# A change to a kernel

A Trainium2 kernel in raw Bass. Each change is traced through the code before it is run; then its result is given, and at the end why.

## The inputs

The reference program's inputs, by name, type and shape:

~~~text
L0_attn_hidden_states: float32 [2, 512, 512]
L0_attn_qkv_w: float32 [512, 1536]
L0_attn_qkv_b: float32 [1536]
L0_attn_out_w: float32 [512, 512]
L0_attn_out_b: float32 [512]
L0_ffn_W_gate: float32 [1376, 512]
L0_ffn_W_up: float32 [1376, 512]
L0_ffn_W_down: float32 [512, 1376]
L1_attn_Win: float32 [64, 512]
L1_attn_bin: float32 [64]
L1_attn_ln1_w: float32 [4, 64]
L1_attn_ln1_b: float32 [4, 64]
L1_attn_phz_re: float32 [4, 64]
L1_attn_phz_im: float32 [4, 64]
L1_attn_lc_re: float32 [4, 64]
L1_attn_lc_im: float32 [4, 64]
L1_attn_sc_lin: float32 [4, 64]
L1_attn_ln2_w: float32 [4, 64]
L1_attn_ln2_b: float32 [4, 64]
L1_attn_W1: float32 [4, 256, 64]
L1_attn_b1: float32 [4, 256]
L1_attn_W2: float32 [4, 64, 256]
L1_attn_b2: float32 [4, 64]
L1_attn_lnl_w: float32 [64]
L1_attn_lnl_b: float32 [64]
L1_attn_Wout: float32 [512, 64]
L1_attn_bout: float32 [512]
L1_ffn_w_gate: float32 [8, 170, 64]
L1_ffn_w_up: float32 [8, 170, 64]
L1_ffn_w_down: float32 [8, 64, 170]
~~~

## The kernel

This version passes the check below. Parts that the changes do not touch are left out, as marked.

~~~python
import numpy as np
import concourse.bass as bass
from concourse import mybir
f32 = mybir.dt.float32
f32r = mybir.dt.float32r
bf16 = mybir.dt.bfloat16
ALU = mybir.AluOpType
ACT = mybir.ActivationFunctionType
AX = mybir.AxisListType
P = 128
B, S, E, H = 2, 512, 512, 32
D = E // H
NT = S // P
KC = E // P
FC = 11
GROUPS = 8
PAIRS = 16
# ... lines 18 to 32 left out
S_BANKS = [[(0, 3, 0)], [(0, 2, 0), (0, 0, 384)], [(0, 1, 0), (1, 1, 256)], [(1, 3, 0)], [(1, 2, 0), (1, 0, 384)]]
T_BANKS = [[(0, 0, 0), (0, 0, 1), (0, 0, 2), (0, 0, 3)], [(0, 1, 1), (0, 1, 2), (0, 1, 3), (0, 3, 3)],
# ... lines 35 to 42 stand in the diff
    if kt == 2:
        return 2 * 512 + 256 * hh
    return (3 * hh + (kt > 0)) * 512 + (384 if kt == 3 else 0)
def triple_slot(k):
    return k * 5 * PAIRS // TRIPLES
# ... lines 48 to 51 left out
def down_in(s):
    f = s - (5 * PAIRS + 1)
    return f if 0 <= f < FC else None
def score_in(s):
    return (s // 5, s % 5) if s < 5 * PAIRS else None
def turn_in(s):
    j = s // 5 - 1
    return (j, s % 5) if 0 <= j < PAIRS else None
def stack_in(s):
    j, i = s // 5, s % 5
    return (j // 2 + 1, i) if j % 2 == 1 and i < 4 and j // 2 + 1 < GROUPS else None
def pv_in(s):
    j, i = s // 5, s % 5
# ... lines 65 to 75 stand in the diff
        if ctx_in(s) is not None:
            at["ctx", ctx_in(s)] = len(at)
        if stack_in(s):
# ... lines 79 to 86 stand in the diff
assert TURNS % 2 == 0
U_QKV, U_FFN, U_DOWN, U_OUT = 0, 12, 12 + 2 * FC, 12 + 3 * FC
UNITS = U_OUT + KC
RAW, SPLIT = 4, 5
W_GATE, W_UP, W_DOWN = range(3)
FLAT = OCT * H8 * C1 // P
HCOLS = FC * P
# ... lines 94 to 126 left out
    return seq
# ... lines 128 to 138 stand in the diff
        if offset is None:
            offset = at[0]
            at[0] += (size + 31) // 32 * 32
        return nc.alloc_sbuf_tensor_at(name, shape, dt, offset=BASE + offset)
# ... lines 143 to 151 left out
    out_bias = sb("out_bias", [P, E], f32)
# ... lines 153 to 164 left out
    X = sb("X", [P, NT, E], f32)
# ... lines 166 to 172 left out
    CN = sb("CN", [P, NT, E], f32)
    o_stack = at[0]
# ... lines 175 to 178 left out
    o_pt = at[0]
# ... lines 180 to 189 left out
    sS = sb("sS", [P, 512], f32)
# ... lines 191 to 194 left out
    rstd = sb("rstd", [P, NT], f32)
# ... lines 196 to 203 stand in the diff
    hsh = [sb(f"hsh{n}", [P, S], f32r, offset=o_stack + 4096 * n) for n in range(2)]
    hsl = [sb(f"hsl{n}", [P, S], f32r, offset=o_stack + 4096 * n + 2048) for n in range(2)]
    CTh = sb("CTh", [P, KC, S], f32r, offset=o_p)
    CTl = sb("CTl", [P, KC, S], f32r, offset=o_p + 8192)
# ... lines 208 to 213 left out
    TU = sb("TU", [P, KC, HCOLS], f32r, offset=o_qk + 22528)
    TD = sb("TD", [P, FC, E], f32r, offset=o_h)
    H1 = sb("H1", [P, FC, S], f32, offset=o_pt)
    w1T = sb("w1T", [P, DEPTH, F1], f32, offset=o_pt + 22528)
    w2T = sb("w2T", [P, DEPTH, 2, C1], f32, offset=o_pt + 22528 + 4096)
# ... lines 219 to 224 left out
    woT = sb("woT", [P, E], f32, offset=o_bias)
    bout = sb("bout", [P, E], f32, offset=o_bias + 2048)
    sel = sb("sel", [8, NT, P], f32, offset=o_bias + 4096)
# ... lines 228 to 230 left out
    xn_last = sb("xn_last", [P, NT, E], f32, offset=o_work)
# ... lines 232 to 238 left out
    winH = sb("winH", [P, KC, 192], f32r, offset=o_h + 3072)
# ... lines 240 to 246 stand in the diff
    tr = [bank(f"tr{n}") for n in range(2)]
# ... lines 248 to 254 stand in the diff
    t1, ab1 = st_, wk12b
# ... lines 256 to 261 left out
    x2_stored = sem("x2_stored")
    raw_in = [sem(f"raw_in{n}") for n in range(RAW)]
    hi_done = sem("hi_done")
    unit_ready = sem("unit_ready")
# ... lines 266 to 272 left out
    turned = sem("turned")
    tr_free = [sem(f"tr_free{n}") for n in range(2)]
# ... lines 275 to 292 left out
    ct_hi = sem("ct_hi")
    o_ready = sem("o_ready")
    s_out = sem("s_out")
    dtanh = sem("dtanh")
    comb = sem("comb")
# ... lines 298 to 307 left out
    small1_in = sem("small1_in")
    x20_in = sem("x20_in")
    xb_in = sem("xb_in")
    arranged = sem("arranged")
    out_used = sem("out_used")
# ... lines 313 to 316 left out
    tu_in = sem("tu_in")
# ... lines 318 to 355 left out
    s1_free = sem("s1_free")
# ... lines 357 to 363 stand in the diff
    def block_of(w, i, k, rows, width):
        return (0 if SIGN[i, k] > 0 else P * FLAT) + (i ^ k) * rows * width
    def arrangement():
        out = []
        for w in (W_GATE, W_UP, W_DOWN):
            rows, width = (C1, H8) if w != W_DOWN else (H8, C1)
            pitch = OCT * width if w == W_DOWN else HCOLS
            for i in range(OCT):
                for k in range(0, OCT, 2):
                    o0, o1 = (block_of(w, i, k + x, rows, width) for x in range(2))
                    src = bass.AP(tensor=tern_d[w].tensor, offset=o0, ap=[[width, rows], [o1 - o0, 2], [1, width]])
                    dst = bass.AP(tensor=arr_d[w].tensor, offset=i * rows * pitch + k * width,
# ... lines 376 to 388 left out
    def unit_free(n):
# ... lines 390 to 392 left out
        if u < U_DOWN:
            return f_ready, FU * b + 12 + u - U_FFN + 1
        if u < U_OUT:
            return down_used, FC * b + u - U_DOWN + 1
        return out_used, KC * b + u - U_OUT + 1
    def hi_by_act(n):
# ... lines 399 to 408 stand in the diff
        @block.sync
        def _(sp):
            for dst, src in ((ident[:, :], A["ident"]), (rope[:, :, :, :], A["rope"]),
                             (tb[:, 0:2 * P], A["mask"])):
                sp.dma_start(dst, src).then_inc(const_in, 16)
            sp.dma_start(qkv_bias[:, :], qkvb_d.partition_broadcast(P)).then_inc(const_in, 16)
            sp.dma_start(out_bias[:, :], outb_d.partition_broadcast(P)).then_inc(const_in, 16)
            copies = list(ARRANGE)
            sp.dma_start(X[:, :, :], x_d[0].rearrange("t p e -> p t e")).then_inc(x_in, 16)
            for b in range(B):
                for u in range(UNITS):
                    n = b * UNITS + u
                    if n >= RAW:
                        sp.wait_ge(unit_ready, n - RAW + 1)
                    sp.dma_start(raw[n % RAW][:, :], w_d[u]).then_inc(raw_in[n % RAW], 16)
                    if b == 0 and u == RAW - 1:
                        for w in range(3):
                            sp.dma_start(wc[w][:, :], A["tern_w"][w]).then_inc(wc_in, 16)
                        for dst, src in ((centre_m[:, :], A["centre"]), (seq_mean[:, :], A["seq_mean"]), (vec[:, :], A["vec"]),
                                         (b1v[:, :], A["b1v"])):
                            sp.dma_start(dst, src).then_inc(small_in, 16)
                    if b == 0 and U_FFN + 4 <= u < U_DOWN:
                        if u == U_FFN + 4:
                            sp.wait_ge(tern_stored, 96)
                        for _ in range(6):
                            if copies:
                                sp.dma_start(*copies.pop(0)).then_inc(arranged, 16)
                    if b == 1 and u == 8:
                        sp.wait_ge(comb, 3 * NT)
                        sp.dma_start(x2_d[0].rearrange("t p e -> p t e"), X[:, :, :]).then_inc(x2_stored, 16)
                    if b == 1 and u == U_FFN:
                        sp.wait_ge(x2_stored, 16)
# ... lines 441 to 451 stand in the diff
                b, i = divmod(t, NT)
                sp.wait_ge(fin, 3 * (t + 1))
                sp.dma_start(out[b, i], X2[b][:, i, :]).then_inc(out_stored, 16)
            sp.wait_ge(out_stored, 16 * B * NT)
        @block.gpsimd
        def _(pool):
            nc.gpsimd.memset(half[:, :], -0.5).then_inc(ones_set, 1)
            nc.gpsimd.memset(V[:, :, :], 1.0).then_inc(ones_set, 1)
            def split(n):
                if not hi_by_act(n):
                    pool.wait_ge(raw_in[n % RAW], 16 * (n // RAW + 1))
                    if n >= SPLIT:
                        pool.wait_ge(*unit_free(n - SPLIT))
                    nc.gpsimd.tensor_scalar(Wh[n % SPLIT][:, :], raw[n % RAW][:, :], 1.0, 0.0, ALU.mult, ALU.add).then_inc(hi_done, 1)
                pool.wait_ge(hi_done, n + 1)
                nc.gpsimd.tensor_tensor(Wl[n % SPLIT][:, :], raw[n % RAW][:, :], F32(Wh[n % SPLIT][:, :]),
                                        ALU.subtract).then_inc(unit_ready, 1)
# ... lines 469 to 478 left out
            def stack(b, g):
                for t in range(2):
# ... lines 481 to 487 stand in the diff
                    nc.gpsimd.tensor_scalar(hi, src, 1.0, 0.0, ALU.mult, ALU.add).then_inc(ts_hi, 1)
                    pool.wait_ge(ts_hi, n + 1)
                    nc.gpsimd.tensor_tensor(lo, src, F32(hi), ALU.subtract).then_inc(ts_ready, 1)
            def polar():
                mult, add, sub = ALU.mult, ALU.add, ALU.subtract
# ... lines 493 to 517 left out
            def norm_rstd(k):
                pool.wait_ge(mv_ready, NT * (k + 1))
                nc.gpsimd.tensor_scalar(vep[:, :], mv[:, :, 1], EPS, 1.0, ALU.add, ALU.mult).then_inc(eps_added, 1)
                pool.wait_ge(eps_added, k + 1)
                nc.gpsimd.tensor_tensor(rstd[:, :], vep[:, :], half[:, 0:NT], ALU.pow).then_inc(rstd_ready, 1)
            pool.wait_ge(ones_set, 2)
            norm_rstd(0)
            for b in range(B):
                u0 = UNITS * b
# ... lines 527 to 534 left out
                stack(b, 0)
                done = 13
                for j in range(PAIRS):
                    if j % 2 == 0 and j // 2 + 1 < GROUPS:
                        stack(b, j // 2 + 1)
                    upto = min(U_DOWN, U_FFN + (2 * FC * (j + 2) + PAIRS - 1) // PAIRS)
                    for n in range(done, upto):
# ... lines 542 to 554 stand in the diff
                    pool.wait_ge(h_ready1, 1 + 2 * (l - 2) + 1)
                nc.gpsimd.tensor_scalar(TAB[l % 2][:, :, 0], ph[:, 4:6, l], 1.0, 0.0, mult, add).then_inc(tab_step, 1)
            def table_double(l, e):
# ... lines 558 to 561 left out
                nc.gpsimd.tensor_scalar(tabB[:, :, 0:m], T[:, :, 0:m], T[:, 1, m - 1:m], 1.0, mult, mult).then_inc(tab_step, 1)
# ... lines 563 to 569 stand in the diff
            pool.wait_ge(wout_in, 16)
            nc.gpsimd.tensor_scalar(winH[:, :, :], winR[:, :, :], 1.0, 0.0, mult, add).then_inc(win_hi, 1)
# ... lines 572 to 576 left out
            for n_step, step in enumerate(STEPS1):
# ... lines 578 to 591 left out
                elif step[0] == "var":
# ... lines 593 to 595 left out
                elif step[0] == "centre" and step[1] % 2 == 1 and step[1] // 2 + 2 < DEPTH:
                    l = step[1] // 2 + 2
                    todo += [(l, -1)] + [(l, e) for e in range(9)]
# ... lines 599 to 605 stand in the diff
                    m = nc.tensor.transpose(tr[n % 2][:, c * P:(c + 1) * P], src, ident[:, :])
                m.then_inc(turned, 1)
            def passes(acc, lh, ll, rh, rl, first, last):
                nc.tensor.matmul(acc, lh, rh, start=first, stop=False)
                nc.tensor.matmul(acc, ll, rh, start=False, stop=False)
                return nc.tensor.matmul(acc, lh, rl, start=False, stop=last)
            def unit(b, u):
                n = UNITS * b + u
                return Wh[n % SPLIT], Wl[n % SPLIT]
            def stack_turn(b, g, i):
                t, p = divmod(i, 2)
                pe.wait_ge(ts_ready, 2 * (GROUPS * b + g) + t + 1)
# ... lines 618 to 626 left out
            nc.tensor.matmul(cx[:, 0:3], V[:, 0, 0:P], asum[:, :], start=True, stop=True).then_inc(tot_ready, 1)
            def norm_turn(k):
                pe.wait_ge(xn_ready, NT * (k + 1))
                for kc in range(KC):
                    n = norm_use(k, kc)
                    if n >= 2:
                        pe.wait_ge(tr_free[n % 2], n // 2)
                    for t in range(NT):
                        m = nc.tensor.transpose(tr[n % 2][:, t * P:(t + 1) * P], NORM[k][1][:, t, kc * P:(kc + 1) * P], ident[:, :])
                    m.then_inc(turned, 1)
            norm_turn(0)
            for b in range(B):
                f0 = FU * b
                for t in range(3):
                    for i in range(NT):
                        n = 4 * t + i
                        if n >= 2:
                            pe.wait_ge(f_free, f0 + n - 1)
# ... lines 645 to 661 stand in the diff
                    if score_in(s):
                        j, i = score_in(s)
# ... lines 664 to 671 stand in the diff
                        if n >= 3:
# ... lines 673 to 677 left out
                    if ctx_in(s) is not None:
                        g = ctx_in(s)
                        pe.wait_ge(cu_ready, GROUPS * b + g + 1)
                        turn(b, ("ctx", g), [CU[:, t * P:(t + 1) * P] for t in range(NT)])
                    for triple in triples_in(s):
                        w, kc = divmod(triple, KC)
                        if kc == 0:
                            pe.wait_ge(unit_ready, UNITS * b + U_FFN + w + 1)
                            pe.wait_ge(f_free, f0 + 12 + w - 1)
                        wh, wl = unit(b, U_FFN + w)
                        c = slice(kc * P, (kc + 1) * P)
                        m = passes(fb[w % 2][:, :], wh[:, c], wl[:, c], XNh[:, kc, :], XNl[:, kc, :], kc == 0, kc == KC - 1)
                        if kc == KC - 1:
                            m.then_inc(f_ready, 1)
                    if score_in(s) and s % 5 == 2:
                        pe.wait_ge(s_half, PAIRS * b + j + 1)
# ... lines 694 to 699 stand in the diff
                        pe.wait_ge(unit_ready, UNITS * b + U_DOWN + f + 1)
                        if f == 0:
                            pe.wait_ge(s_free, 5 * PAIRS * (b + 1))
                            pe.wait_ge(f_free, f0 + FU)
                        wh, wl = unit(b, U_DOWN + f)
                        for t in range(NT):
# ... lines 706 to 711 stand in the diff
                        turn(b, ("p", j, i), [PR[j % 2][:, hh, p_off(qt) + kt * P:p_off(qt) + kt * P + P] for hh, kt, qt in T_BANKS[i]])
                    if pv_in(s) and pv_in(s)[1] < NT:
                        g, kt = pv_in(s)
                        gp = PAIRS * b + 2 * g
                        if kt == 0:
                            for x in range(5):
                                pe.wait_ge(*copied(b, ("p", 2 * g + 1, x)))
                            pe.wait_ge(f_free, f0 + 12)
                            if GROUPS * b + g:
                                pe.wait_ge(cu_ready, GROUPS * b + g)
                        for h in range(4):
                            c = t_col(h % 2, kt)
                            m = nc.tensor.matmul(cx[32 * h:32 * h + 32, kt * P:S], V[:, kt, (4 * g + h) * 32:(4 * g + h + 1) * 32],
                                                 PT[(gp + h // 2) % 3][:, c:c + S - kt * P], start=kt == 0, stop=kt == NT - 1,
# ... lines 726 to 756 stand in the diff
                    if u >= 2:
                        pe.wait_ge(g1_free, u - 1)
# ... lines 759 to 765 stand in the diff
                        for x in range(2):
                            last = norm_use(B + b, 2 + x)
                            pe.wait_ge(tr_free[last % 2], last // 2 + 1)
                T, (xh, xl) = (TG, TU)[mm], XN1[b]
                for kc in range(2 * halfway, 2 * halfway + 2):
                    lhs = T[:, kc, f * P:(f + 1) * P]
                    nc.tensor.matmul(fb[mm][:, :], lhs, xh[:, kc, :], start=kc == 0, stop=False)
# ... lines 773 to 787 left out
            for step in STEPS1:
                kind = step[0]
                if kind == "item":
                    it = step[2]
                    if it[0] == "hid":
                        hidden_item(step[1], *it[1:])
# ... lines 794 to 799 stand in the diff
                    pe.wait_ge(comb, 3 * NT * B)
                    for x in range(2):
                        last = norm_use(3, 2 + x)
                        pe.wait_ge(tr_free[last % 2], last // 2 + 1)
                    for b in range(B):
                        cols = slice(64 * (1 - b), 64 * (1 - b) + P)
# ... lines 806 to 820 left out
                elif kind == "rsT":
                    q = step[1]
                    pe.wait_ge(rs_ready, q + 1)
                    nc.tensor.transpose(tr[1][0:8, P:2 * P], rs1[:, :], ident[:, :]).then_inc(rst_ready, 1)
                elif kind == "spread":
                    q = step[1]
                    pe.wait_ge(rt_ready, q + 1)
                    if q == 0:
                        pe.wait_ge(small1_in, 80)
# ... lines 830 to 855 left out
            for t in range(B * NT):
# ... lines 857 to 859 left out
                rows = slice(64 * b, 64 * b + 64)
                nc.tensor.matmul(sc[t % 2][:, :], y2[rows, i * P:(i + 1) * P], woT[rows, :], start=True, stop=True).then_inc(s1_free, 1)
        @block.scalar
        def _(act):
            def copy_out(n, dst):
                act.wait_ge(turned, n + 1)
# ... lines 866 to 872 stand in the diff
                    act.dma_start(F32(T[:, kc, :]), arr_d[w][kc * P:(kc + 1) * P, :]).then_inc(done, 16)
# ... lines 874 to 876 left out
            def norm_hi(k):
                for kc in range(KC):
                    copy_out(norm_use(k, kc), NORM[k][2][0][:, kc, :]).then_inc(xh_ready, 1)
            def split_hi(n):
                act.wait_ge(raw_in[n % RAW], 16 * (n // RAW + 1))
                if n >= SPLIT:
                    act.wait_ge(*unit_free(n - SPLIT))
                act.wait_ge(hi_done, n)
                nc.scalar.activation(Wh[n % SPLIT][:, :], raw[n % RAW][:, :], ACT.Copy).then_inc(hi_done, 1)
            norm_hi(0)
            split_hi(0)
            for b in range(B):
# ... lines 889 to 892 left out
                if b == 0:
                    act.wait_ge(tern_ready, 6)
                    for w in range(3):
                        for x, src in enumerate((wp[w], wm[w])):
                            act.dma_start(tern_d[w][x].rearrange("(p n) -> p n", p=P), F32(src[:, :])).then_inc(tern_stored, 16)
                    act.wait_ge(tern_stored, 96)
                for s in range(SLOTS):
                    if score_in(s):
# ... lines 901 to 907 stand in the diff
                            e = nc.scalar.activation(PR[j % 2][:, hh, p_off(qt):p_off(qt) + w], sc[n % 3][:, c:c + w], ACT.Exp,
                                                     bias=nm[:, j % 2, S_COL[i] + x:S_COL[i] + x + 1], scale=-1.0)
                        e.then_inc(s_free, 1)
                    for w in ffn_units_after(s):
                        if w % 2 == 0:
# ... lines 913 to 917 left out
                                act.wait_ge(mask_ready, 2)
# ... lines 919 to 926 stand in the diff
                        nc.scalar.activation(hsh[f % 2][:, :], HT[:, f, :], ACT.Copy).then_inc(hs_hi, 1)
                    for u in range(U_DOWN, UNITS):
                        if s == DOWN_HI[u - U_DOWN]:
                            split_hi(UNITS * b + u)
                    if turn_in(s) and turn_in(s)[1] in T_BY_ACT:
                        j, i = turn_in(s)
# ... lines 933 to 966 stand in the diff
                    if x == 0:
                        act.wait_ge(*hidden(b, 2 * FC - 2))
# ... lines 969 to 983 stand in the diff
                    _, n, it = step
                    if it[0] == "hid" and it[3] == 0 and it[4] == 1:
# ... lines 986 to 991 left out
                        nc.scalar.activation(t1[:, :], fb[0][:, :], ACT.Tanh, scale=scales[:, 0:1]).then_inc(t1_ready, 1)
# ... lines 993 to 1009 left out
                elif kind == "turn":
                    act.wait_ge(out_used, KC * B)
# ... lines 1012 to 1017 left out
                elif kind == "rsT":
                    q = step[1]
                    act.wait_ge(rst_ready, q + 1)
                    nc.scalar.activation(rT[:, :], tr[1][0:8, P:2 * P], ACT.Copy).then_inc(rt_ready, 1)
# ... lines 1022 to 1040 left out
        def _(dve):
            def minus_hi(n, dst, hi):
# ... lines 1043 to 1049 stand in the diff
            nc.vector.tensor_copy(maskL[:, :], tb[:, 0:P]).then_inc(mask_ready, 1)
            nc.vector.tensor_copy(maskR[:, :], tb[:, P:2 * P]).then_inc(mask_ready, 1)
            def norm_stats(k):
                if k in (1, 2):
                    dve.wait_ge(xb_in, 16 * k)
                elif k == 0:
                    dve.wait_ge(x_in, 16)
                if k:
                    dve.wait_ge(xn_ready, NT * k)
                for t in range(NT):
                    nc.vector.bn_stats(stat[:, t, :], NORM[k][0][:, t, :]).then_inc(stats, 1)
                for t in range(NT):
                    dve.wait_ge(stats, NT * k + t + 1)
                    nc.vector.bn_aggr(mv[:, t, :], stat[:, t, :]).then_inc(mv_ready, 1)
            def norm_rows(k):
                dve.wait_ge(mv_ready, NT * (k + 1))
                dve.wait_ge(rstd_ready, k + 1)
                for t in range(NT):
                    nc.vector.tensor_scalar(NORM[k][1][:, t, :], NORM[k][0][:, t, :], mv[:, t, 0:1], rstd[:, t:t + 1],
                                            ALU.subtract, ALU.mult).then_inc(xn_ready, 1)
            def norm_lo(k):
                for kc in range(KC):
                    dve.wait_ge(xh_ready, KC * k + kc + 1)
                    minus_hi(norm_use(k, kc), NORM[k][2][1][:, kc, :], NORM[k][2][0][:, kc, :])
# ... lines 1074 to 1076 left out
            for b in range(B):
                if b == 0:
                    dve.wait_ge(tot_ready, 1)
                    mean = 1.0 / (OCT * H8 * C1)
                    nc.vector.tensor_scalar(theta[:, 0, :], cx[:, 0:3], mean, 0.5, ALU.mult, ALU.mult).then_inc(theta_ready, 1)
                    nc.vector.tensor_scalar(theta[:, 1, :], cx[:, 0:3], mean, -0.5, ALU.mult, ALU.mult).then_inc(theta_ready, 1)
# ... lines 1083 to 1087 left out
                for t in range(3):
                    for i in range(NT):
# ... lines 1090 to 1099 left out
                        if t == 2:
                            if b == 0 and i == 0:
                                dve.wait_ge(ones_set, 2)
                            nc.vector.tensor_tensor(V[:, i, :].rearrange("p (h c) -> p h c", c=32)[:, :, 0:D],
                                                    acc.rearrange("p (h d) -> p h d", d=D), bias.rearrange("p (h d) -> p h d", d=D),
                                                    ALU.add).then_inc(f_free, 1)
# ... lines 1106 to 1108 left out
                        nc.vector.tensor_tensor(rx[r % 2][:, :], acc, bias, ALU.add).then_inc(f_free, 1)
# ... lines 1110 to 1119 left out
                        nc.vector.tensor_tensor(QK[t][:, :, i, :], r1[r % 2][:, :].rearrange("p (g c) -> p g c", c=64),
                                                r2[:, :].rearrange("p (g c) -> p g c", c=64), ALU.add).then_inc(qk_ready, 1)
                for i in (1, 3):
                    stack_out(b, 0, i)
                for s in range(SLOTS):
                    if score_in(s):
# ... lines 1126 to 1129 left out
                        if i == 2:
                            m = nc.vector.tensor_reduce(nm[:, j % 2, col:col + 2], sc[n % 3][:, :].rearrange("p (a c) -> p a c", a=2),
                                                        AX.X, ALU.min)
                        else:
                            for x, (hh, qt, c) in enumerate(S_BANKS[i]):
                                m = nc.vector.tensor_reduce(nm[:, j % 2, col + x:col + x + 1], sc[n % 3][:, c:c + P * (qt + 1)],
                                                            AX.X, ALU.min)
# ... lines 1137 to 1143 stand in the diff
                            dve.wait_ge(*copied(b, ("ctx", g - 1)))
                        nc.vector.reciprocal(rinv[:, :], c3[:, :, D]).then_inc(rinv_ready, 1)
                        dve.wait_ge(rinv_ready, GROUPS * b + g + 1)
                        nc.vector.tensor_tensor(CN[:, :, g * 64:(g + 1) * 64].rearrange("p t (h d) -> p t h d", d=D),
                                                c3[:, :, 0:D].rearrange("p (t h) d -> p t h d", t=NT),
                                                rinv[:, :].rearrange("p (t h) -> p t h", t=NT).unsqueeze(3).broadcast_to([P, NT, 4, D]),
                                                ALU.mult).then_inc(tr_free[n % 2], 1)
                    for w in ffn_units_after(s):
                        n = FC * b + w // 2
                        dve.wait_ge(f_ready, FU * b + 12 + w + 1)
                        if w % 2 == 0:
# ... lines 1155 to 1157 left out
                            nc.vector.scalar_tensor_tensor(out=ab[:, :], in0=tb[:, :], scalar=1.0, in1=fb[0][:, :],
                                                           op0=ALU.add, op1=ALU.mult).then_inc(f_free, 1)
                        else:
                            dve.wait_ge(*hidden(b, w - 1))
                            nc.vector.tensor_tensor(HT[:, w // 2, :], ab[:, :], fb[1][:, :], ALU.mult)\
# ... lines 1163 to 1170 stand in the diff
                        j, i = turn_in(s)
                        gp = PAIRS * b + j
                        if i == 1 and gp == 0:
# ... lines 1174 to 1197 stand in the diff
                    dve.wait_ge(comb, 3 * n + 1)
                    dve.wait_ge(s_out, n + 1)
                    nc.vector.tensor_tensor(ab[:, :], ab[:, :], sS[:, :], ALU.mult).then_inc(comb, 1)
# ... lines 1201 to 1210 stand in the diff
                ins.then_inc(conv_step, 1)
                dve.wait_ge(conv_step, steps[0])
            dve.wait_ge(comb, 3 * NT * B)
# ... lines 1214 to 1219 left out
            def normed(q):
                dve.wait_ge(rb_ready, q + 1)
                dve.wait_ge(ds_ready, q + 1)
                nc.vector.tensor_tensor(y_[:, :], dS[:, :], tr[0][:, :], ALU.mult).then_inc(y_ready, 1)
                dve.wait_ge(y_ready, q + 1)
            for step in STEPS1:
                kind = step[0]
                if kind == "item":
                    _, n, it = step
                    if it[0] == "hid" and it[4] == 1:
# ... lines 1230 to 1232 left out
                        if mm == 0:
# ... lines 1234 to 1236 left out
                            nc.vector.scalar_tensor_tensor(out=ab1[:, :], in0=t1[:, :], scalar=1.0, in1=fb[0][:, :],
                                                           op0=ALU.add, op1=ALU.mult).then_inc(g1_free, 1)
                        else:
# ... lines 1240 to 1242 left out
                            nc.vector.tensor_tensor(H1[:, f, :], ab1[:, :], fb[1][:, :], ALU.mult).then_inc(g1_free, 1)
                    if it[0] == "down" and it[3] == FC - 1:
                        _, b, pr, f = it
                        for t in range(2):
# ... lines 1247 to 1250 left out
                            nc.vector.scalar_tensor_tensor(out=Ds[b][:, 2 * pr + t, :], in0=t1[:, :], scalar=1.0, in1=dn1[t][:, :],
                                                           op0=ALU.add, op1=ALU.mult).then_inc(ds1_ready, 1)
# ... lines 1253 to 1359 left out
        for kc in range(KC):
# ... lines 1361 to 1392 left out
def kernel(**inputs):
# ... lines 1394 to 1397 left out
    A = {name: nc.dram_tensor(name, a.shape, mybir.dt.from_np(a.dtype), kind="ExternalInput").ap() for name, a in arrays.items()}
# ... lines 1399 to 1402 left out
~~~

## The check

Each version is built for the chip and then run in the instruction-level simulator with its race detector on. The run must end, and the outputs must be finite and agree with the reference within bounds. A version can fail by a data race, a semaphore race, a deadlock, NaN or inf, wrong values, a read of memory that it has not written, or a refusal by the build. The simulator fills memory that was never written with NaN and refuses most reads of bytes that still belong to an earlier tile.

## Change 1, to the kernel above

~~~diff
--- before.py
+++ after.py
@@ -35,8 +35,10 @@
            [(0, 2, 2), (0, 2, 3), (1, 2, 2), (1, 2, 3)],
            [(1, 0, 0), (1, 0, 1), (1, 0, 2), (1, 0, 3)], [(1, 1, 1), (1, 1, 2), (1, 1, 3), (1, 3, 3)]]
 T_BY_ACT = (0, 2, 3)
-SLOTS = 5 * (PAIRS + 3)
+SLOTS = 5 * PAIRS + FC + 1
 TRIPLES = 2 * FC * KC
+LAST_DOWN = 5 * PAIRS + FC
+NORM_STATS, NORM_ROWS, NORM_TURN = 5 * PAIRS + 4, 5 * PAIRS + 6, 5 * PAIRS + 8
 def p_off(qt):
     return P * qt * (qt + 1) // 2
 def t_col(hh, kt):
@@ -65,11 +67,10 @@
     return ((j - 3) // 2, i) if j % 2 == 1 and 3 <= j <= 2 * GROUPS + 1 else None
 def ctx_in(s):
     j, i = s // 5, s % 5
-    return (j - 4) // 2 if j % 2 == 0 and j >= 4 and i == 0 and (j - 4) // 2 < GROUPS else None
+    g = (j - 4) // 2
+    return g if j % 2 == 0 and j >= 4 and i == (1 if g < GROUPS - 1 else 0) and g < GROUPS else None
 def turn_order():
     at = {}
-    for kc in range(KC):
-        at["xn", kc] = len(at)
     for i in range(4):
         at["stack", 0, i] = len(at)
     for s in range(SLOTS):
@@ -79,8 +80,12 @@
             at["stack", *stack_in(s)] = len(at)
         if turn_in(s):
             at["p", *turn_in(s)] = len(at)
-    for kc in range(KC):
-        at["ctxf", kc] = len(at)
+        if s == NORM_TURN:
+            for kc in range(KC):
+                at["xn", kc] = len(at)
+        if s == LAST_DOWN:
+            for kc in range(KC):
+                at["ctxf", kc] = len(at)
     return at
 TURN = turn_order()
 TURNS = len(TURN)
@@ -128,11 +133,11 @@
 def seq_count(seq, name, q):
     return sum(1 for x in seq if x[0] == name and x[1] == q)
 STEPS1 = steps1()
-DOWN_HI = [5 * PAIRS - 4 + n for n in range(FC + KC)]
+DOWN_HI = [min(5 * PAIRS - 3 + n, LAST_DOWN) for n in range(FC + KC)]
 AHEAD, HS = 2, 4
 def down_number(b, pr, f):
     return FC * (2 * b + pr) + f
-def program(nc, A, out, stop_after_block0=False):
+def program(nc, A, out):
     at = [0]
     def sb(name, shape, dt, offset=None):
         size = int(np.prod(shape[1:])) * (2 if dt == bf16 else 4)
@@ -196,8 +201,8 @@
     rinv = sb("rinv", [P, 16], f32)
     assert BASE + at[0] <= nc.sbuf_usable_end, at[0]
     xn_first = sb("xn_first", [P, NT, E], f32, offset=o_h)
-    xn_later = sb("xn_later", [P, NT, E], f32, offset=o_pt)
-    XB = sb("XB", [P, NT, E], f32, offset=o_pt + 8192)
+    xn_later = [sb(f"xn_later{b}", [P, NT, E], f32, offset=o_pt + 10240 * ((PAIRS * (b + 1) - 3) % 3)) for b in range(B)]
+    XB = sb("XB", [P, NT, E], f32, offset=o_stack + 8192)
     rx = [sb(f"rx{n}", [P, E], f32, offset=o_h + 8192 + 2048 * n) for n in range(2)]
     r1 = [sb(f"r1{n}", [P, E], f32, offset=o_h + 12288 + 2048 * n) for n in range(2)]
     r2 = sb("r2", [P, E], f32, offset=o_h + 16384)
@@ -240,7 +245,7 @@
     winL = sb("winL", [P, KC, 192], f32r, offset=o_h + 6144)
     XN1 = [(XNh, XNl), (XMh, XMl)]
     X2 = [X20, X]
-    NORM = [(X, xn_first, XN1[0]), (XB, xn_later, XN1[0]), (XB, xn_later, XN1[0]), (X, xn_last, XN1[1])]
+    NORM = [(X, xn_first, XN1[0]), (XB, xn_later[0], XN1[0]), (XB, xn_later[1], XN1[0]), (X, xn_last, XN1[1])]
     def bank(name):
         return nc.alloc_psum_tensor(name, [P, 512], f32)
     sc = [bank(f"sc{n}") for n in range(3)]
@@ -248,7 +253,7 @@
     cx = bank("cx")
     fb = [bank(f"fb{n}") for n in range(2)]
     dn = [sc[0], sc[1], sc[2], fb[0]]
-    ob = [fb[1], cx]
+    ob = [fb[1], cx, tr[0], tr[1]]
     OUT_TILES = (3, 0, 1, 2)
     dn1 = [sc[2], cx]
     MT, MZ = [tz, z_], [y_, dS]
@@ -357,7 +362,7 @@
     fin = sem("fin")
     scale_ready = sem("scale_ready")
     x_d, w_d, qkvb_d, outb_d = A["x"], A["w0"], A["qkv_b"], A["out_b"]
-    x2_d = out if stop_after_block0 else nc.dram_tensor("x2_scratch", (B, NT, P, E), f32, kind="Internal").ap()
+    x2_d = nc.dram_tensor("x2_scratch", (B, NT, P, E), f32, kind="Internal").ap()
     tern_d = [nc.dram_tensor(f"tern{w}", (2, P * FLAT), f32, kind="Internal").ap() for w in range(3)]
     arr_d = [nc.dram_tensor(f"arranged{w}", shape, f32, kind="Internal").ap() for w, shape in
              enumerate(((E, HCOLS), (E, HCOLS), (HCOLS, E)))]
@@ -399,10 +404,12 @@
         u = n % UNITS
         return u < U_FFN or u >= U_DOWN
     def copied(b, key):
-        n = TURNS * b + TURN[key]
+        n = use(b, key)
         return tr_free[n % 2], n // 2 + 1
     def norm_use(k, kc):
-        return TURNS * k + TURN["xn", kc] if k <= B else TURNS * B + KC + kc
+        return kc if k == 0 else use(k - 1, ("xn", kc)) if k <= B else KC + TURNS * B + kc
+    def use(b, key):
+        return KC + TURNS * b + TURN[key]
     def hidden(b, w):
         return f_free, FU * b + 12 + w + 1
     with nc.Block() as block:
@@ -441,11 +448,6 @@
                         sp.dma_start(X[:, :, :], x_d[1].rearrange("t p e -> p t e")).then_inc(x_in, 16)
             assert not copies
             sp.wait_ge(arranged, 16 * len(ARRANGE))
-            if stop_after_block0:
-                sp.wait_ge(comb, 3 * NT * B)
-                sp.dma_start(x2_d[1].rearrange("t p e -> p t e"), X[:, :, :]).then_inc(x2_stored, 16)
-                sp.wait_ge(x2_stored, 16 * B)
-                return
             sp.wait_ge(proj_ready, 1)
             sp.dma_start(F32(TD[:, :, :]), arr_d[W_DOWN].rearrange("(c p) e -> p c e", p=P)).then_inc(td_in, 16)
             for t in range(B * NT):
@@ -481,7 +483,7 @@
                     n = 2 * (GROUPS * b + g) + t
                     if n >= 2:
                         b0, g0 = divmod(GROUPS * b + g - 1, GROUPS)
-                        pool.wait_ge(turned, TURNS * b0 + TURN["stack", g0, 2 * t + 1] + 1)
+                        pool.wait_ge(turned, use(b0, ("stack", g0, 2 * t + 1)) + 1)
                     src = QK[t][:, g, :, :].rearrange("p t (h d) -> p (t h) d", d=D).unsqueeze(2).broadcast_to([P, 16, 2, D])
                     dst = TS[t][:, :, :].rearrange("p n (a c d) -> p n a c d", a=2, c=2)
                     hi, lo = (dst[:, :, :, 0, :], dst[:, :, :, 1, :]) if t == 0 else (dst[:, :, 0, :, :], dst[:, :, 1, :, :])
@@ -542,13 +544,11 @@
                         split(u0 + n)
                     done = max(done, upto)
                 for n in range(done, UNITS):
-                    split(u0 + n)
+                    if n == U_DOWN + 8:
+                            split(u0 + n)
                 if b == 0:
                     polar()
-                if not (stop_after_block0 and b):
-                    norm_rstd(b + 1)
-            if stop_after_block0:
-                return
+                norm_rstd(b + 1)
             mult, add, sub = ALU.mult, ALU.add, ALU.subtract
             def table_start(l):
                 if l >= 2:
@@ -563,7 +563,7 @@
                 pool.wait_ge(tab_step, base + 2)
                 nc.gpsimd.tensor_tensor(T[:, 0, m:2 * m], tabA[:, 0, 0:m], tabB[:, 1, 0:m], sub).then_inc(tab_step, 1)
                 nc.gpsimd.tensor_tensor(T[:, 1, m:2 * m], tabB[:, 0, 0:m], tabA[:, 1, 0:m], add).then_inc(tab_step, 1)
-            pool.wait_ge(turned, TURNS * (B - 1) + TURN["p", PAIRS - 1, 4] + 1)
+            pool.wait_ge(turned, use(B - 1, ("p", PAIRS - 1, 4)) + 1)
             table_start(0)
             for e in range(9):
                 table_double(0, e)
@@ -599,7 +599,7 @@
         @block.tensor
         def _(pe):
             def turn(b, key, blocks):
-                n = TURNS * b + TURN[key]
+                n = use(b, key)
                 if n >= 2:
                     pe.wait_ge(tr_free[n % 2], n // 2)
                 for c, src in enumerate(blocks):
@@ -645,17 +645,20 @@
                         elif b and n == 0:
                             pe.wait_ge(comb, 3 * NT * (b - 1) + 1)
                         elif b:
-                            pe.wait_ge(s_out, NT * b - 1)
+                            pe.wait_ge(s_out, NT * (b - 1) + 1)
                         for kc in range(KC):
                             if i == 0:
                                 pe.wait_ge(unit_ready, UNITS * b + U_QKV + 4 * t + kc + 1)
                             if n == 0:
-                                pe.wait_ge(*copied(b, ("xn", kc)))
+                                n0 = norm_use(b, kc)
+                                pe.wait_ge(tr_free[n0 % 2], n0 // 2 + 1)
                             wh, wl = unit(b, U_QKV + 4 * t + kc)
                             c = slice(i * P, (i + 1) * P)
                             m = passes(fb[n % 2][:, :], XNh[:, kc, c], XNl[:, kc, c], wh[:, :], wl[:, :], kc == 0, kc == KC - 1)
                             if kc == KC - 1:
                                 m.then_inc(f_ready, 1)
+                if b:
+                    pe.wait_ge(comb, 3 * NT * b)
                 for i in range(4):
                     stack_turn(b, 0, i)
                 for s in range(SLOTS):
@@ -664,8 +667,6 @@
                         g, n = j // 2, 5 * PAIRS * b + s
                         if n == 0:
                             pe.wait_ge(mask_ready, 2)
-                        elif s == 0:
-                            pe.wait_ge(comb, 3 * NT * b)
                         if i == 0:
                             for x in range(4):
                                 pe.wait_ge(*copied(b, ("stack", g, x)))
@@ -694,6 +695,9 @@
                         score(sc[n % 3], q, k, j, *S_BANKS[2][1]).then_inc(s_ready, 1)
                     if stack_in(s):
                         stack_turn(b, *stack_in(s))
+                    if s == LAST_DOWN:
+                        for kc in range(2):
+                            turn(b, ("ctxf", kc), [CN[:, t, kc * P:(kc + 1) * P] for t in range(NT)])
                     if down_in(s) is not None:
                         f = down_in(s)
                         pe.wait_ge(hs_ready, FC * b + f + 1)
@@ -706,6 +710,9 @@
                             c = slice(t * P, (t + 1) * P)
                             m = passes(dn[t][:, :], hsh[f % 2][:, c], hsl[f % 2][:, c], wh[:, :], wl[:, :], f == 0, f == FC - 1)
                         m.then_inc(down_used, 1)
+                    if s == LAST_DOWN:
+                        for kc in range(2, KC):
+                            turn(b, ("ctxf", kc), [CN[:, t, kc * P:(kc + 1) * P] for t in range(NT)])
                     if turn_in(s):
                         j, i = turn_in(s)
                         pe.wait_ge(s_free, 5 * PAIRS * b + 5 * j + (3 if i < 2 else 5))
@@ -726,31 +733,22 @@
                                                  skip_group_check=True)
                         if kt == NT - 1:
                             m.then_inc(pv_done, 1)
+                    if s == NORM_TURN:
+                        norm_turn(b + 1)
                 for kc in range(KC):
-                    pe.wait_ge(*copied(b, ("ctx", GROUPS - 1)))
-                    turn(b, ("ctxf", kc), [CN[:, t, kc * P:(kc + 1) * P] for t in range(NT)])
-                for first in (0, 2):
-                    if first:
-                        if not (stop_after_block0 and b):
-                            norm_turn(b + 1)
-                        pe.wait_ge(s_out, NT * b + 2)
-                    for kc in range(KC):
-                        if not first:
-                            pe.wait_ge(*copied(b, ("ctxf", kc)))
-                            pe.wait_ge(unit_ready, UNITS * b + U_OUT + kc + 1)
-                        wh, wl = unit(b, U_OUT + kc)
-                        for x in range(2):
-                            i = OUT_TILES[first + x]
-                            c = slice(i * P, (i + 1) * P)
-                            m = passes(ob[x][:, :], CTh[:, kc, c], CTl[:, kc, c], wh[:, :], wl[:, :], kc == 0, kc == KC - 1)
-                            if kc == KC - 1 and x == 0:
-                                m.then_inc(o_ready, 1)
-                        if first:
+                    pe.wait_ge(*copied(b, ("ctxf", kc)))
+                    pe.wait_ge(unit_ready, UNITS * b + U_OUT + kc + 1)
+                    wh, wl = unit(b, U_OUT + kc)
+                    for x, i in enumerate(OUT_TILES):
+                        if kc == 0 and x == 2:
+                            pe.wait_ge(*copied(b, ("ctxf", KC - 2)))
+                            pe.wait_ge(*copied(b, ("ctxf", KC - 1)))
+                        c = slice(i * P, (i + 1) * P)
+                        m = passes(ob[x][:, :], CTh[:, kc, c], CTl[:, kc, c], wh[:, :], wl[:, :], kc == 0, kc == KC - 1)
+                        if x == NT - 1:
                             m.then_inc(out_used, 1)
                         elif kc == KC - 1:
                             m.then_inc(o_ready, 1)
-            if stop_after_block0:
-                return
             def hidden_item(n, b, f, mm, halfway):
                 u = 2 * (FC * b + f) + mm
                 if halfway == 0:
@@ -759,7 +757,7 @@
                     elif mm == 0:
                         pe.wait_ge(comb, 3 * NT * (B - 1) + 1)
                     else:
-                        pe.wait_ge(s_out, NT * B - 1)
+                        pe.wait_ge(s_out, NT * (B - 1) + 1)
                     if b == 0 and f == 0:
                         pe.wait_ge((tg_in, tu_in)[mm], 16 * KC)
                     if f == 0 and mm == 0:
@@ -794,6 +792,7 @@
                     else:
                         down_item(*it[1:])
                 elif kind == "turn":
+                    pe.wait_ge(comb, 3 * NT * B)
                     norm_turn(3)
                 elif kind == "proj":
                     pe.wait_ge(win_ready, 1)
@@ -866,7 +865,7 @@
                 return nc.scalar.activation(dst, tr[n % 2][:, :], ACT.Copy)
             def stack_out(b, g, i):
                 t, p = divmod(i, 2)
-                n = TURNS * b + TURN["stack", g, i]
+                n = use(b, ("stack", g, i))
                 copy_out(n, (QS, KS)[t][g % 2][:, p, :]).then_inc(tr_free[n % 2], 1)
             def load_rows(w, T, done, chunks):
                 for kc in chunks:
@@ -901,7 +900,7 @@
                         j, i = score_in(s)
                         n = 5 * PAIRS * b + s
                         if i == 0 and j >= 2:
-                            act.wait_ge(turned, TURNS * b + TURN["p", j - 2, 4] + 1)
+                            act.wait_ge(turned, use(b, ("p", j - 2, 4)) + 1)
                         act.wait_ge(m_ready, n + 1)
                         for x, (hh, qt, c) in enumerate(S_BANKS[i]):
                             w = P * (qt + 1)
@@ -919,8 +918,8 @@
                             nc.scalar.activation(tb[:, :], fb[0][:, :], ACT.Tanh, scale=0.5).then_inc(tanh_ready, 1)
                     if stack_in(s) and stack_in(s)[1] % 2 == 0:
                         stack_out(b, *stack_in(s))
-                    if down_in(s) is not None:
-                        f = down_in(s)
+                    if down_in(s + 1) is not None:
+                        f = down_in(s + 1)
                         act.wait_ge(*hidden(b, 2 * f + 1))
                         if f >= 2:
                             act.wait_ge(down_used, FC * b + f - 1)
@@ -933,34 +932,39 @@
                         gp = PAIRS * b + j
                         if i == 0 and gp >= 3:
                             act.wait_ge(pv_done, (gp - 3) // 2 + 1)
-                        n = TURNS * b + TURN["p", j, i]
+                        n = use(b, ("p", j, i))
                         copy_out(n, PT[gp % 3][:, 512 * i:512 * i + 512]).then_inc(tr_free[n % 2], 1)
                     if pv_in(s) and pv_in(s)[1] == NT:
                         g = pv_in(s)[0]
                         act.wait_ge(pv_done, GROUPS * b + g + 1)
                         if g:
-                            act.wait_ge(turned, TURNS * b + TURN["ctx", g - 1] + 1)
+                            act.wait_ge(turned, use(b, ("ctx", g - 1)) + 1)
                         nc.scalar.activation(CU[:, :], cx[:, :], ACT.Copy).then_inc(cu_ready, 1)
-                        if g == GROUPS - 1 and not (stop_after_block0 and b):
-                            if b:
-                                act.wait_ge(x2_stored, 16)
-                            act.dma_start(XB[:, :, :], (x2_d[0] if b else x_d[1]).rearrange("t p e -> p t e")).then_inc(xb_in, 16)
-                            if b:
-                                load_rows(W_UP, TU, tu_in, range(KC - 1))
-                                for dst, src in ((w1T[:, :, :], A["w1T"]), (w2T[:, :, :, :], A["w2T"]), (woT[:, :], A["woT"]),
-                                                 (sel[:, :, :], A["sel"]), (bout[:, :], A["bout"].partition_broadcast(P))):
-                                    act.dma_start(dst, src).then_inc(small1_in, 16)
-                    if b == B - 1 and s == 5 * PAIRS and not stop_after_block0:
+                    if s == 5 * PAIRS:
+                        if b:
+                            act.wait_ge(x2_stored, 16)
+                        act.dma_start(XB[:, :, :], (x2_d[0] if b else x_d[1]).rearrange("t p e -> p t e")).then_inc(xb_in, 16)
+                    if s == NORM_TURN:
+                        norm_hi(b + 1)
+                    if b == B - 1 and s == LAST_DOWN - 1:
+                        load_rows(W_UP, TU, tu_in, range(KC - 1))
+                        for dst, src in ((w1T[:, :, :], A["w1T"]), (w2T[:, :, :, :], A["w2T"]), (woT[:, :], A["woT"]),
+                                         (sel[:, :, :], A["sel"]), (bout[:, :], A["bout"].partition_broadcast(P))):
+                            act.dma_start(dst, src).then_inc(small1_in, 16)
+                    if s == LAST_DOWN:
+                        for kc in range(KC):
+                            copy_out(use(b, ("ctxf", kc)), CTh[:, kc, :]).then_inc(ct_hi, 1)
+                    if b == B - 1 and s == 5 * PAIRS:
                         act.wait_ge(*copied(b, ("stack", GROUPS - 1, 3)))
                         act.wait_ge(arranged, 16 * len(ARRANGE))
                         load_rows(W_GATE, TG, tg_in, range(KC))
-                for kc in range(KC):
-                    copy_out(TURNS * b + TURN["ctxf", kc], CTh[:, kc, :]).then_inc(ct_hi, 1)
-                if b == B - 1 and not stop_after_block0:
-                    act.wait_ge(turned, TURNS * b + TURN["ctxf", KC - 1] + 1)
+                if b == B - 1:
+                    act.wait_ge(turned, use(b, ("ctxf", KC - 1)) + 1)
                     load_rows(W_UP, TU, tu_in, [KC - 1])
+                if b < B - 1:
+                    split_hi(UNITS * (b + 1))
                 act.wait_ge(down_used, FC * (b + 1))
-                if b == B - 1 and not stop_after_block0:
+                if b == B - 1:
                     act.dma_start(winR[:, :, :], A["win"]).then_inc(wout_in, 16)
                     act.dma_start(X20[:, :, :], x2_d[0].rearrange("t p e -> p t e")).then_inc(x20_in, 16)
                 for x, i in enumerate(OUT_TILES):
@@ -969,15 +973,9 @@
                     else:
                         act.wait_ge(comb, 3 * (NT * b + x - 1) + 1)
                     nc.scalar.activation(tb[:, :], dn[i][:, :], ACT.Tanh, scale=0.25).then_inc(dtanh, 1)
-                    if x == 1 and not (stop_after_block0 and b):
-                        norm_hi(b + 1)
-                        if b < B - 1:
-                            split_hi(UNITS * (b + 1))
                 if b == 0:
                     act.wait_ge(polar_ready, 1)
                     nc.scalar.activation(decay[:, :], ph[:, 7, :], ACT.Tanh).then_inc(decay_ready, 1)
-            if stop_after_block0:
-                return
             for step in STEPS1:
                 kind = step[0]
                 if kind == "item":
@@ -1043,7 +1041,7 @@
                 nc.vector.tensor_tensor(dst, tr[n % 2][:, :], F32(hi), ALU.subtract).then_inc(tr_free[n % 2], 1)
             def stack_out(b, g, i):
                 t, p = divmod(i, 2)
-                n = TURNS * b + TURN["stack", g, i]
+                n = use(b, ("stack", g, i))
                 dve.wait_ge(turned, n + 1)
                 nc.vector.tensor_copy((QS, KS)[t][g % 2][:, p, :], tr[n % 2][:, :]).then_inc(tr_free[n % 2], 1)
             dve.wait_ge(const_in, 80)
@@ -1137,7 +1135,7 @@
                         m.then_inc(m_ready, 1)
                     if ctx_in(s) is not None:
                         g = ctx_in(s)
-                        n = TURNS * b + TURN["ctx", g]
+                        n = use(b, ("ctx", g))
                         dve.wait_ge(turned, n + 1)
                         c3 = tr[n % 2][:, :].rearrange("p (n c) -> p n c", c=32)
                         if g:
@@ -1163,8 +1161,8 @@
                                 .then_inc(f_free, 1)
                     if stack_in(s) and stack_in(s)[1] % 2 == 1:
                         stack_out(b, *stack_in(s))
-                    if down_in(s) is not None:
-                        f = down_in(s)
+                    if down_in(s + 1) is not None:
+                        f = down_in(s + 1)
                         dve.wait_ge(hs_hi, FC * b + f + 1)
                         nc.vector.tensor_tensor(hsl[f % 2][:, :], HT[:, f, :], F32(hsh[f % 2][:, :]), ALU.subtract).then_inc(hs_ready, 1)
                     if turn_in(s) and turn_in(s)[1] not in T_BY_ACT:
@@ -1174,24 +1172,27 @@
                             dve.wait_ge(tern_stored, 96)
                         if i == 1 and gp >= 3:
                             dve.wait_ge(pv_done, (gp - 3) // 2 + 1)
-                        n = TURNS * b + TURN["p", j, i]
+                        n = use(b, ("p", j, i))
                         dve.wait_ge(turned, n + 1)
                         nc.vector.tensor_copy(PT[gp % 3][:, 512 * i:512 * i + 512], tr[n % 2][:, :])\
                             .then_inc(tr_free[n % 2], 1)
-                more = not (stop_after_block0 and b)
-                for kc in range(KC):
-                    dve.wait_ge(ct_hi, KC * b + kc + 1)
-                    minus_hi(TURNS * b + TURN["ctxf", kc], CTl[:, kc, :], CTh[:, kc, :])
-                if more:
-                    norm_stats(b + 1)
-                    norm_rows(b + 1)
+                    if s == NORM_STATS:
+                        norm_stats(b + 1)
+                    if s == NORM_ROWS:
+                        norm_rows(b + 1)
+                    if s == NORM_TURN:
+                        norm_lo(b + 1)
+                    if s == LAST_DOWN:
+                        for kc in range(KC):
+                            dve.wait_ge(ct_hi, KC * b + kc + 1)
+                            minus_hi(use(b, ("ctxf", kc)), CTl[:, kc, :], CTh[:, kc, :])
                 dve.wait_ge(x_in, 16 * (b + 1))
                 for x, i in enumerate(OUT_TILES):
                     n = NT * b + x
-                    dve.wait_ge(*((o_ready, 3 * b + x + 1) if x < 3 else (out_used, KC * (b + 1))))
+                    dve.wait_ge(*((o_ready, (NT - 1) * b + x + 1) if x < NT - 1 else (out_used, KC * (b + 1))))
                     if n:
                         dve.wait_ge(comb, 3 * n)
-                    nc.vector.tensor_tensor(sS[:, :], ob[x % 2][:, :], out_bias[:, :], ALU.add).then_inc(s_out, 1)
+                    nc.vector.tensor_tensor(sS[:, :], ob[x][:, :], out_bias[:, :], ALU.add).then_inc(s_out, 1)
                     dve.wait_ge(dtanh, n + 1)
                     nc.vector.scalar_tensor_tensor(out=ab[:, :], in0=tb[:, :], scalar=1.0, in1=dn[i][:, :],
                                                    op0=ALU.add, op1=ALU.mult).then_inc(comb, 1)
@@ -1201,10 +1202,6 @@
                     dve.wait_ge(comb, 3 * n + 2)
                     nc.vector.scalar_tensor_tensor(out=X[:, i, :], in0=ab[:, :], scalar=0.25, in1=X[:, i, :],
                                                    op0=ALU.mult, op1=ALU.add).then_inc(comb, 1)
-                    if x == 1 and more:
-                        norm_lo(b + 1)
-            if stop_after_block0:
-                return
             steps = [0]
             def step_done(ins):
                 steps[0] += 1
~~~

### Trace

1. The hunks, in order.
 - Constants: `SLOTS` goes from 95 to 5·16+11+1 = 92; `LAST_DOWN` = 91; `NORM_STATS, NORM_ROWS, NORM_TURN` = 84, 86, 88.
 - `ctx_in` and `turn_order` are renumbered; "xn" and "ctxf" move inside the slot loop.
 - `DOWN_HI` shifts by one and is capped at 91; `stop_after_block0` goes.
 - `xn_later` becomes two buffers over PT slots; `XB` moves to `o_stack + 8192`.
 - `NORM` names both; `ob` becomes four banks (`fb[1]`, `cx`, `tr[0]`, `tr[1]`).
 - `copied`, `norm_use` and the new `use` renumber `tr` uses with an offset of KC.
 - SP: the early return is removed.
 - Pool: the stack wait is renumbered; the tail loop gets `if n == U_DOWN + 8:`; `norm_rstd` becomes unconditional; the table wait is renumbered.
 - PE: waits on `s_out` and `comb` move; ctxf turns, `norm_turn` and the output projection are reordered.
 - ACT: XB load, `norm_hi`, row loads, ctxf copies and the `hs_hi` slot move.
 - DVE: `norm_stats`, `norm_rows`, `norm_lo` and the ctxf low parts move into slots; `ob[x]` replaces `ob[x % 2]`.

2. Turn numbering. Does the parity assertion hold, and is every key generated within 92 slots? The count is 4 first stack turns + 7·4 later stacks + 16·5 p turns + 8 ctx + 4 xn + 4 ctxf = 128, which is even. The last p turn is at s = 84. The last ctx is g = 7, j = 18, i = 0, so s = 90. PV for g = 7 has j = 17, s = 85 to 89. All are below 92, and s = 88 and s = 91 exist. The assertion `assert TURNS % 2 == 0` holds.

3. `norm_use`. For k = 0 it gives 0 to 3; `use(0, ("stack", 0, 0))` is 4+0+0 = 4; k = 3 gives KC+128·2+kc = 260 to 263, right after block 1's last use, 259. No number is repeated or skipped.

4. `xn_later` offsets. (16−3)%3 = 1 gives `o_pt + 10240`; (32−3)%3 = 29%3 = 2 gives `o_pt + 20480`. A slot is 10240 bytes and the buffer takes 4·512·4 = 8192, so it stays in its slot. It belongs to pair gp = 13 or 29. The rows are written at s = 86 on DVE. PV for group g = 6 reads gp 12 and 13 at s = 75 to 78. DVE's own p copy for gp = 15 or 31 at i = 1 waits `pv_done >= (gp-3)//2+1`: for 15 that is 7, which covers g = 6. Slot 13 is free by s = 86 in DVE order.

5. `XB` at `o_stack + 8192`. The DMA issues on ACT at s = 80. ACT has passed `act.wait_ge(m_ready, n + 1)` for s = 79, which follows DVE reading that score bank, which follows the PE scores that read QS and KS. `hsh`/`hsl` end at `o_stack + 8192`, so they do not overlap it. The allocation lines 175 to 178 are left out, so what else lies there is not settled by the printed lines.

6. Pool's tail loop. The new text is:
 `for n in range(done, UNITS):` / `if n == U_DOWN + 8:` / `split(u0 + n)`.
 U_DOWN = 12+22 = 34, U_OUT = 45, UNITS = 49. In the pair loop, `upto = min(U_DOWN, U_FFN + (2*FC*(j+2)+PAIRS-1)//PAIRS)`; at j = 0 it is 12 + (44+15)//16 = 15; at j = 8 it is 12 + (220+15)//16 = 26; at j = 15 it is 12 + 389//16 = 36, capped to 34. So `done` = 34 at the end. The old loop split units 34 to 48. Does the new loop split anything other than 42? No: for n = 34 to 41 and 43 to 48 the body does nothing.

7. Could another engine supply the missing increments? `unit_ready` in the printed lines is incremented by Pool's `tensor_tensor` in `split`, once per unit. ACT's `split_hi` increments only `hi_done`. `hi_by_act` is `u < U_FFN or u >= U_DOWN`, so ACT makes the high part of down units, but the low part `Wl`, and its `unit_ready`, come from `split`. After the FFN units of block 0, `unit_ready` stands at 34.

8. PE at s = 81: `down_in(81)` = 81−81 = 0, so f = 0, and the line `pe.wait_ge(unit_ready, UNITS * b + U_DOWN + f + 1)` asks for 34+0+1 = 35. Could Pool's one remaining split reach 35? In `split(42)`, `hi_by_act(42)` is true, so Pool goes directly to `pool.wait_ge(hi_done, 43)`.

9. Can `hi_done` reach 43? ACT follows `DOWN_HI` = [77, 78, 79, 80, 81, ...]. `split_hi(34)` to `split_hi(37)` need raw units 34 to 37, whose loads on SP wait `unit_ready >= n-3`, at most 34: satisfied. `split_hi(38)` at s = 81 waits for raw unit 38, use 38//4+1 = 10 of slot 2. SP loads it only after `sp.wait_ge(unit_ready, n - RAW + 1)` = 35. So SP stays at unit 38, ACT stays in `split_hi(38)`, and `hi_done` stops at 38.

10. The cycle: Pool waits for `hi_done` 43, ACT waits for raw 38, SP waits for `unit_ready` 35, which only Pool increments, and Pool is stopped in front. PE waits for the same 35. DVE reaches s = 86, where `norm_rows(1)` waits `rstd_ready >= 2`, given by `norm_rstd(b + 1)`, which stands after Pool's loop. No engine can move. The Trainium skill's hang page lists an unsatisfiable set of semaphore waits as a usual cause of a hang.

11. Remaining places, briefly. `ob` on `tr[0]`, `tr[1]` waits for ctxf KC−2 and KC−1 to be copied, which covers both banks' last uses. The next QKV products wait `s_out >= NT*(b-1)+1`, and x = 0 is the one that reads `fb[1]`, so `fb[1]` is released. `norm_stats(1)` at s = 84 waits `xb_in`, given by the s = 80 load, which ACT issues after `split_hi(37)` or near it. In any case execution of these past s = 81 on PE is cut off by step 10.

12. Weighing. The omission of 14 of 15 tail splits is met in block 0 on every schedule: the waits in steps 8 and 9 depend on counts, not timing. A race on the moved XB is possible only through unseen allocation lines and is not shown. The forecast is that the kernel builds and then stops in block 0 around slot 81, with SP, Pool, PE and ACT waiting on each other.

Verdict before the run: it deadlocks (chance of passing: 2 in 100).

### Result

The version deadlocked.

~~~text
DeadlockException: Deadlock detected!
simulate(): machine quiescent with 22 timeline(s) still parked — deadlock:
  core 0 I-3125: parked on SemWait { wait: SyncWait { sync_type: semaphore, id: 109, ant_name: Some("unit_ready"), wait_mode: sem_ge_imm, wait_value: Some(35), wait_reg: None }, receive_overhead_ns: 12 }
  core 0 I-378: parked on SemWait { wait: SyncWait { sync_type: semaphore, id: 109, ant_name: Some("unit_ready"), wait_mode: sem_ge_imm, wait_value: Some(35), wait_reg: None }, receive_overhead_ns: 0 }
  core 0 I-6865: parked on SemWait { wait: SyncWait { sync_type: semaphore, id: 106, ant_name: Some("raw_in2"), wait_mode: sem_ge_imm, wait_value: Some(160), wait_reg: None }, receive_overhead_ns: 4 }
  core 0 I-751: parked on SemWait { wait: SyncWait { sync_type: semaphore, id: 108, ant_name: Some("hi_done"), wait_mode: sem_ge_imm, wait_value: Some(43), wait_reg: None }, receive_overhead_ns: 35 }
[cut]
~~~

## Trying a fix

Steps 6 to 10 found it: both `unit_ready` 35 waits (PE, SP), `raw_in2` 160 = 16·10 (ACT) and `hi_done` 43 (Pool) come from skipping `split` for units 34 to 41; the message is cut. Every tail unit needs `split`, with `norm_rstd` at `U_DOWN + 8`.

~~~diff
--- before.py
+++ after.py
@@ -546,8 +546,8 @@
                 for n in range(done, UNITS):
                     if n == U_DOWN + 8:
-                            split(u0 + n)
+                        norm_rstd(b + 1)
+                    split(u0 + n)
                 if b == 0:
                     polar()
-                norm_rstd(b + 1)
             mult, add, sub = ALU.mult, ALU.add, ALU.subtract
             def table_start(l):
~~~

All tail units are split again. A late `norm_rstd` would stop PE in `norm_turn` at slot 88, while unit 48 needs `down_used` 10 from slot 90. Before unit 42 it needs only the slot 84 statistics, and slot 88's unit 41 is already split. `polar` stays after the loop. The chief remaining risk is a race hidden by the stop, on `XB` or `xn_later`, where left-out allocations matter; the counts favour a pass. Chance of passing: 86 in 100.

The patched version passed the check.

The run confirms that the kernel completes with the two lines together; the move of `norm_rstd` was not tested alone, and the patched version was not run on a chip. The patch cures the fault and gives up no part of the change. "with `norm_rstd` at `U_DOWN + 8`" is one place that works: by the counts, just before unit 43 would fit too. The forecast left the `XB` and `xn_later` risk to left-out lines. Its "would stop PE in `norm_turn` at slot 88" names the wrong wait: with a late `norm_rstd` the vector engine stops in `norm_rows` at slot 86, before it makes the low part for f = 7, so PE stops in slot 88 at its `hs_ready` wait, ahead of `norm_turn`. The deadlock that it predicts stands.

## Why change 1 failed

The code gives the rule: a wait needs an increment that can still be issued. The kernel before the change kept it by splitting each tail unit, and by running `norm_rows(b + 1)` and `norm_turn(b + 1)` after the slots, so a late `norm_rstd` held up no down product. A chip would hang as well; the Trainium skill's page on hangs names unsatisfiable semaphore waits as a cause.

The trace in hindsight. The forecast of a deadlock was right, by the real cause; steps 6 to 9 decided it, and their counts hold.

Step 10 is false in "DVE reaches s = 86". The vector engine stops at s = 81: its copy for j = 15, i = 1 waits on `turned`, and the tensor engine issues that transpose only after the `unit_ready` wait of the same slot, where it is parked. The cycle stands without it. The trace also missed that a late `norm_rstd` would stop the kernel even with the tail splits restored, the vector engine first, in `norm_rows` at `NORM_ROWS`.

Step 5 left the `XB` overlap open on left-out allocation lines. The patched version keeps that placement and passes the check, which settles the doubt for the simulator only.

To carry over. When an edit puts a condition around a call inside a loop that feeds a counting semaphore, count the increments that remain and compare them with the first wait beyond them. When the edit also moves a consumer earlier, check which later trips of the loop now depend on a call that stands after it.
